# A change to a kernel

A Trainium2 kernel in raw Bass for eight cores. Each change is traced through the code before it is run; then its result is given, and at the end why.

## The inputs

From the reference program:

~~~python
kernel_name = 'mk_hybrid_d2_jaxref_r8_7bf472'
~~~

The reference program's inputs, by name, type and shape, before any split over the cores:

~~~text
L0_attn_a_hidden_states: float32 [4, 512, 256]
L0_attn_a_in_proj_w: float32 [512, 256]
L0_attn_a_gate_proj_w: float32 [512, 256]
L0_attn_a_out_proj_w: float32 [256, 512]
L0_attn_a_conv_weight: float32 [512, 4]
L0_attn_a_conv_bias: float32 [512]
L0_attn_a_dt_w: float32 [8, 64]
L0_attn_a_dt_b: float32 [8]
L0_attn_a_A_log: float32 [8, 64]
L0_attn_a_B: float32 [8, 64]
L0_attn_a_C: float32 [8, 64]
L0_attn_a_D: float32 [8, 64]
L0_attn_b_Wq: float32 [256, 256]
L0_attn_b_Wk: float32 [64, 256]
L0_attn_b_Wv: float32 [64, 256]
L0_attn_b_memory: float32 [64, 64]
L0_attn_b_memory_norm: float32 [64, 1]
L0_attn_b_memory_weight: float32 [1]
L0_ffn_SU_ug: float32 [256]
L0_ffn_SU_dp: float32 [1024]
L0_ffn_Wscale_ug: float32 [2048]
L0_ffn_Wscale_dp: float32 [256]
L0_ffn_W_up: float32 [1024, 256]
L0_ffn_W_gate: float32 [1024, 256]
L0_ffn_W_down: float32 [256, 1024]
L1_attn_a_W_c: float32 [256, 64]
L1_attn_a_b_c: float32 [64]
L1_attn_a_W_d: float32 [64, 768]
L1_attn_a_b_d: float32 [768]
L1_attn_a_W_o: float32 [256, 256]
L1_attn_a_b_o: float32 [256]
L1_attn_b_w_attn: float32 [256, 288]
L1_attn_b_w_out: float32 [256, 256]
L1_ffn_ln1_w: float32 [256]
L1_ffn_ln2_w: float32 [256]
L1_ffn_Wq: float32 [256, 256]
L1_ffn_Wk: float32 [256, 256]
L1_ffn_Wv: float32 [256, 256]
L1_ffn_Wo: float32 [256, 256]
L1_ffn_A: float32 [256, 16]
L1_ffn_B: float32 [16, 1024]
L1_ffn_W_in_base: float32 [1024, 256]
L1_ffn_W_up_base: float32 [1024, 256]
L1_ffn_W_down: float32 [256, 1024]
~~~

## The kernel

This version passes the check below. Parts that the changes do not touch are left out, as marked.

~~~python
from contextlib import ExitStack
import concourse.bass as bass
from concourse import mybir
P = 128
F32 = mybir.dt.float32
BF16 = mybir.dt.bfloat16
ALU = mybir.AluOpType
ACT = mybir.ActivationFunctionType
AX = mybir.AxisListType
CORES = 8
SEQS, T, D = 4, 512, 256
SHARERS = CORES // SEQS
TT = T // P
HALVES = 2
H = T // HALVES
HT = H // P
DK = D // P
INNER = 512
CT = INNER // P
TAPS = 4
# ... lines 21 to 25 left out
HEADS = 16
# ... lines 27 to 38 left out
MIXED = ["ssm", "ffn", "local", "ffn", "latent", "modulated", "shared", "modulated"]
LAST = len(MIXED) - 1
# ... lines 41 to 45 left out
    def next(self, key, by=1):
        self.count += by
        self.values[key] = self.count
        return self.sem, by
    def at(self, key):
        return self.sem, self.values.get(key, 1)
class Bank:
    def __init__(self, tensor, filled, act, dve):
        self.t, self.filled, self.act, self.dve = tensor, filled, act, dve
        self.fills = {"act": 0, "dve": 0}
        self.last = None
    def wait_free(self, pe):
        if self.last:
            pe.wait_ge((self.act if self.last == "act" else self.dve).sem, self.fills[self.last])
    def will_drain(self, engine):
        self.fills[engine] += 1
        self.last = engine
    def fill(self, key, engine):
        self.will_drain(engine)
        return self.filled.next(key)
# ... lines 66 to 70 left out
    kind = MIXED[l]
# ... lines 72 to 81 left out
    kind = MIXED[l]
# ... lines 83 to 121 left out
    return next((a, b) for a, b in SPANS if a <= n < b)
# ... lines 123 to 127 left out
def first_half_ahead():
    def parts(s, what, *names):
        return [(name, 2, s, what) for name in names or LEVELS]
    def early(a, b):
        return [("early", n) for n in range(a, b) if split(n)]
    return [("nT", 1, 0), ("hid", 1, 0, 0), ("nT", 1, 1), ("fold_down", 2), ("hid", 1, 0, 1), ("fold_down", 3), ("hid", 1, 0, 2),
            ("wo_a",), ("hid", 1, 0, 3), ("hid", 1, 1, 0), ("down", 1, 0), ("hid", 1, 1, 1), ("added", 1, 0), ("stats", 2, 0),
            ("norm", 2, 0), ("hid", 1, 1, 2), ("nT", 2, 0), ("projection", 2, 0, "k"), ("projection", 2, 0, "q"),
            *parts(0, "k", "rest"), *parts(0, "q", "rest"), ("hid", 1, 1, 3), *parts(0, "k", "second", "parted"),
            *parts(0, "q", "second", "parted"), ("values", 2, 0), *[("elu", 2, 0, i) for i in range(ELU_PARTS)],
            ("down", 1, 1), ("added", 1, 1), ("stats", 2, 1), *early(0, 1), ("norm", 2, 1), *early(1, 4), ("nT", 2, 1),
            ("projection", 2, 1, "k"), *early(4, 5), *parts(1, "k", "rest"), ("projection", 2, 1, "q"), *early(5, 6),
# ... lines 140 to 146 stand in the diff
    later = {}
    gaps = {}
    def spread_out(stages, a, b, weights=WORK):
        total = sum(weight(x, weights) for x in stages)
# ... lines 151 to 162 left out
    early, late2 = cut(2, 0, 3)
    spread_out(early, 2 * (FIRST[2, 1, 0] + 2), 2 * (FIRST[2, 1, 0] + 16))
    spread_out(onward(4, 0), 2 * (FIRST[4, 1, 0] + 2), 2 * (FIRST[5, 0, 0] - LEAD))
    early, late4 = cut(4, 1, 6)
    spread_out(early, 2 * (FIRST[5, 0, 0] + 2), 2 * (FIRST[5, 0, 0] + 14))
    between, late5 = cut(5, 0, 8)
    early, late5 = late5[:3], late5[3:]
# ... lines 170 to 172 left out
    after = {0: merged(late2, onward(2, 1), 7), 1: merged(late4, between, 0),
             2: merged(late5, onward(5, 1), 4),
             3: merged(late6, onward(6, 1), 4),
             4: [("hT", LAST, 0), ("rank", LAST, 0)] + hidden_stages(LAST, 0) + [("store",)]}
# ... lines 177 to 213 left out
    ring, drained = {}, [-3, -2, -1]
# ... lines 215 to 217 left out
        ring[key], drained[i] = i, until
    for n, stage in enumerate(PLAN):
        name, *args = stage
        m, at = rows_of(stage), 10 * n
# ... lines 222 to 255 left out
def build(nc, d, out, values):
    with ExitStack() as ctx:
# ... lines 258 to 279 left out
        conv_w = sb("conv_w", [P, CT, TAPS])
        ssm_vec = sb("ssm_vec", [P, 5, CT])
# ... lines 282 to 308 left out
        ssm_in, at = cut(small, 0, [P, DK, INNER])
        ssm_gate, at = cut(small, at, [P, DK, INNER])
        ssm_out, at = cut(small, at, [P, CT, D])
        loc_q, at = cut(small, at, [P, DK, D])
        loc_kv, at = cut(small, at, [P, DK, 2, 64])
        loc_mem, at = cut(small, at, [P, DK, 4 * 65])
        mod_qkv, at = cut(small, 0, [P, DK, 3 * D])
        mod_b, at = cut(small, at, [P, FF])
        lat_vb, at = cut(small, at, [P, D])
        lat_ob, at = cut(small, at, [P, D])
        sh_q, at = cut(wide[:, 0, :], 0, [P, DK, 2, D])
        sh_o, at = cut(wide[:, 0, :], at, [P, DK, D])
        sh_k, at = cut(wide[:, 0, :], at, [P, DK, 2, P])
        sh_v, at = cut(wide[:, 0, :], at, [P, DK, 16])
        sh_rot, at = cut(wide[:, 0, :], at, [P, 2, T])
        x_own, at = cut(wide[:, 0, :], at, [P, HT, D])
        nrm_own, at = cut(wide[:, 0, :], at, [P, HT, D])
        nT_own, at = cut(wide[:, 0, :], at, [P, DK, H])
        modT, at = cut(wide[:, 0, :], at, [RANK, H])
        rankT, at = cut(wide[:, 0, :], at, [P, HALVES, H])
        x = sb("x", [P, TT, D])
        nrm = sb("nrm", [P, TT, D])
        nT = sb("nT", [P, DK, T])
# ... lines 332 to 347 left out
        exact = sb("exact", [P, 2, T])
        rest = sb("rest", [P, 2, T])
        part = sb("part", [P, 4, 3, T], BF16)
        probs = sb("probs", [P, 2, 4, H])
# ... lines 352 to 355 left out
        oT = sb("oT", [P, 2, H])
        recip = sb("recip", [P, HT, 4])
        hT = sb("hT", [P, DK, T])
        rotated = hT[:, 0, :]
# ... lines 360 to 366 stand in the diff
        sa, at = cut(q_all, at, [P, 2, T])
        su, at = cut(q_all, at, [P, 2, T])
        comb, at = cut(q_all, at, [P, CT, T])
        ss = silu_g[:, 0, :]
# ... lines 371 to 374 left out
        stage_ug, at = cut(k_all, 0, [P, 2, DK * FF])
        stage_ug = stage_ug.rearrange("p w (k f) -> p w k f", k=DK)
        stage_down, at = cut(k_all, at, [P, FJ, D])
        stage_wo, at = cut(k_all, at, [P, DK, D])
        had, at = cut(k_all, at, [P, P])
        had_minus, at = cut(k_all, at, [P, P])
        ff_out, at = cut(k_all, at, [P, D])
# ... lines 382 to 388 stand in the diff
        ssm_w_in = signal("ssm_w_in")
        ssm_gate_in = signal("ssm_gate_in")
        late_in = signal("late_in")
# ... lines 392 to 394 left out
        vec_in = signal("vec_in")
        first_in = signal("first_in")
        fold_in = signal("fold_in")
# ... lines 398 to 425 left out
        conv_tap = signal("conv_tap")
        skipped = signal("skipped")
        zeros_set = signal("zeros_set")
        ssm_x = signal("ssm_x")
        ssm_dve = signal("ssm_dve")
# ... lines 431 to 444 left out
        def ring(*key):
            return single[RING[key]]
        def tiles(s):
            return slice(HT * s, HT * s + HT)
        def tokens(s):
            return slice(H * s, H * s + H)
# ... lines 451 to 470 left out
        def stack(engine, l, s, what, level):
# ... lines 472 to 482 left out
            for r, term in enumerate(TERMS8 if kind == "local" else TERMS16):
# ... lines 484 to 487 left out
                src = part[0:rows_in(l, what), n, level, 0:columns_in(l, what)]
                if what == "k" and kind in ("local", "shared"):
                    dst = keys_of(l)[rows, 0:8, tokens(s)]
                elif what == "k":
                    dst = keys_of(l)[rows, :, tokens(s)]
                elif kind == "local":
                    dst = q_pairs[s][rows, :, :]
                else:
                    dst = q_alone[s][rows, :, :]
                sig = pool_stacked if on_pool(s, what, level) else stacked[s][what]
                engine.dma_start(dst, src).then_inc(*sig.next(l, 16))
        def on_pool(s, what, level):
            return what == "k" and s == 1 and level in POOL_LEVELS
        def wait_stacked(engine, l, s, what):
# ... lines 502 to 508 stand in the diff
                def product(dst, pairs):
                    for i, (w, v) in enumerate(pairs):
                        last = nc.tensor.matmul(dst, w, v, start=i == 0, stop=i == len(pairs) - 1)
                    return last
                def to_channels(b, src, t0):
                    for c in range(DK):
                        for t in range(HT):
                            last = nc.tensor.transpose(by_half(b)[:, c, t * P:t * P + P],
                                                       src[:, t0 + t, c * P:c * P + P], ident[:, :])
                    return last
                def nT_(l, s):
# ... lines 520 to 527 left out
                    to_channels(b, nrm, HT * s).then_inc(*b.fill(("nT", l, s), "act"))
                def nT_own_():
                    b = ring("nT_own")
                    b.wait_free(pe)
                    pe.wait_ge(*own_ready.at(HALVES - 1))
                    to_channels(b, nrm_own, 0).then_inc(*b.fill("nT_own", "act"))
                def hT_(l, s):
# ... lines 535 to 538 left out
                    to_channels(b, heads_out, HT * s).then_inc(*b.fill(("hT", l, s), "act"))
                def latent_c(l, s):
                    b = ring("c", l, s)
                    pe.wait_ge(*resident.at("all"))
                    pe.wait_ge(*ring("nT", l, s).act.at(("nT", l, s)))
                    b.wait_free(pe)
                    product(b.t[:, 0:H], [(lat_c[:, k, :], nT[:, k, tokens(s)]) for k in range(DK)])\
                        .then_inc(*b.fill(("c", l, s), "dve"))
                def projection(l, s, what):
                    kind = MIXED[l]
                    if kind == "shared":
                        pe.wait_ge(*shared_in.at("all"))
                    if kind == "modulated":
                        pe.wait_ge(*scaled.at("all"))
                    own = l == LAST and what == "q"
                    src, cols = (nT_own, slice(0, H)) if own else (nT, tokens(s))
# ... lines 555 to 558 left out
                    else:
                        pe.wait_ge(*ring("nT", l, s).act.at(("nT", l, s)))
                    if kind == "local":
                        pe.wait_ge(*first_in.at("all"))
                    if kind == "shared":
# ... lines 564 to 569 left out
                        last.then_inc(*b.fill(("proj", l, s, what), "dve"))
# ... lines 571 to 573 left out
                    for c in range(DK):
                        o = (what == "k") * D + c * P
                        dst = by_half(b)[:, c, :]
# ... lines 577 to 587 left out
                def values_of(l, s):
# ... lines 589 to 591 left out
                    for t in range(HT):
                        ts = slice((HT * s + t) * P, (HT * s + t + 1) * P)
                        dst = by_half(b)[:, t, :]
# ... lines 595 to 630 left out
                def early_scores(m):
# ... lines 632 to 651 left out
                def scores(n):
# ... lines 653 to 672 left out
                    last.then_inc(*b.fill(("scores", n), "act"))
                def values_product(n):
# ... lines 675 to 685 left out
                    pe.wait_ge(*score[n % 2].act.at(("exp", n)))
# ... lines 687 to 693 left out
                def turn_out(q):
                    b = ring("turned", q)
                    b.wait_free(pe)
                    pe.wait_ge(*pv.act.at(q))
                    for t in range(HT):
                        last = nc.tensor.transpose(b.t[:, t * P:t * P + P], oT[:, q % 2, t * P:t * P + P], ident[:, :])
                    last.then_inc(*b.fill(("turned", q), "dve"))
                def out_product(l, s):
# ... lines 702 to 708 left out
                    last.then_inc(*b.fill(("out", l, s), "dve"))
                def mlp_input(l, s):
                    return (nT_own, slice(0, H)) if l == LAST else (nT, tokens(s))
                def rank(l, s):
                    src, cols = mlp_input(l, s)
# ... lines 714 to 716 left out
                    product(b.t[0:RANK, H:2 * H], [(mod_a[:, k, :], src[:, k, cols]) for k in range(DK)])
                    pe.wait_ge(*ring("hT", l, s).act.at(("hT", l, s)))
                    product(b.t[0:RANK, 0:H], [(mod_oa[:, k, :], hT[:, k, tokens(s)]) for k in range(DK)])\
                        .then_inc(*b.fill(("rank", l, s), "dve"))
                def hid(l, s, j):
                    kind = MIXED[l]
                    i = int(kind == "modulated")
                    src, cols = mlp_input(l, s)
                    if j == 0:
# ... lines 726 to 734 stand in the diff
                        o = slice((2 * j + c) * P, (2 * j + c + 1) * P)
                        ts = slice(c * H, c * H + H)
                        product(b.t[:, 1, ts], [(up_w[i][:, k, o], src[:, k, cols]) for k in range(DK)])
                    for c in range(2):
                        o = slice((2 * j + c) * P, (2 * j + c + 1) * P)
                        ts = slice(c * H, c * H + H)
                        for k in range(DK):
                            last = nc.tensor.matmul(b.t[:, 0, ts], gate_w[i][:, k, o], src[:, k, cols], start=k == 0,
                                                    stop=kind != "modulated" and k == DK - 1)
                        if kind == "modulated":
                            if j == 0 and c == 0:
                                pe.wait_ge(*ring("rank", l, s).dve.at(("rank", l, s)))
                            last = nc.tensor.matmul(b.t[:, 0, ts], mod_b[:, o], rankT[:, s, :], start=False, stop=True)
                    last.then_inc(*b.fill(("hid", l, s, j), "dve"))
                def down(l, s):
# ... lines 750 to 752 left out
                    if not i:
                        pe.wait_ge(*down_folded.at("down"))
                    for t in range(HT):
                        for j in range(FJ):
                            if t == 0 and j % 2 == 0:
                                pe.wait_ge(*score[HIDS[l, s, j // 2] % 2].dve.at(("hid", l, s, j // 2)))
                            last = nc.tensor.matmul(by_half(b)[:, t, :], hidden[s][:, j, t * P:t * P + P],
                                                    down_w[i][:, j, :], start=j == 0, stop=j == FJ - 1)
                    last.then_inc(*b.fill(("down", l, s), "dve"))
                def fold_wide(i):
                    w, k, n = folds[i]
                    b, cols = fold_bank(i), slice(n * T, n * T + T)
                    b.wait_free(pe)
                    product(b.t[:, :], [(had[:, :], stage_ug[:, w, 0, cols]),
                                        ((had, had_minus)[k][:, :], stage_ug[:, w, 1, cols])])\
                        .then_inc(*b.fill(("fold", i), "act"))
                def fold_down(i):
                    b = ring("fold_down", i)
                    b.wait_free(pe)
                    pe.wait_ge(*butterfly.at("down"))
                    nc.tensor.matmul(b.t[:, :], had[:, :], down_w[0][:, 2 * i:2 * i + 2, :].rearrange("p j d -> p (j d)"),
                                     start=True, stop=True).then_inc(*b.fill(("fold_down", i), "dve"))
                def wo_a():
                    b = ring("wo_a")
                    pe.wait_ge(*wo_in.at("all"))
                    b.wait_free(pe)
                    for k in range(DK):
# ... lines 780 to 800 stand in the diff
                    def to_dt(c):
                        b = single[0]
                        if c == 0:
                            b.wait_free(pe)
                        pe.wait_ge(*ssm_x.at(c))
                        last = nc.tensor.matmul(b.t[0:SSM_HEADS, :], dt_w[:, c, :], sx[:, c, :],
                                                start=c == 0, stop=c == CT - 1)
                        if c == CT - 1:
                            last.then_inc(*b.fill("dt", "dve"))
                    pe.wait_ge(*ssm_gate_in.at("all"))
# ... lines 811 to 826 stand in the diff
                    def to_heads(c):
                        b = single[1 + c % 2]
                        b.wait_free(pe)
                        nc.tensor.matmul(b.t[:, :], spread[:, c, :], dt8, start=True, stop=True)\
                            .then_inc(*b.fill(("dtc", c), "dve"))
                    def to_out(c):
                        if c == 0:
                            out_bank.wait_free(pe)
                        pe.wait_ge(*comb_ready.at(c))
                        for t in range(TT):
                            last = nc.tensor.matmul(out_bank.t[:, t // 2, t % 2 * D:t % 2 * D + D], comb[:, c, t * P:t * P + P],
                                                    ssm_out[:, c, :], start=c == 0 and t % 2 == 0, stop=c == CT - 1 and t % 2 == 1)
                            if c == CT - 1 and t % 2 == 1:
# ... lines 840 to 857 stand in the diff
                        m = rows_of(stage)
                        if name == "step" and real(args[0]):
                            scores(args[0])
                        if m is not None:
# ... lines 862 to 866 left out
                            values_product(n)
                    if peaks_at(stage) is not None:
                        turn_peaks(peaks_at(stage))
                    if turned_at(stage) is not None:
# ... lines 871 to 877 stand in the diff
            def _(dve):
                def link(ins):
                    ins.then_inc(*dve_link.next("link"))
# ... lines 881 to 884 left out
                def var(l, s):
# ... lines 886 to 889 left out
                    if l == 1:
                        b = score[0]
                        dve.wait_ge(*b.filled.at(("out", 0, s)))
# ... lines 893 to 906 left out
                def norm(l, s):
                    dve.wait_ge(*rstd_ready.at((l, s)))
                    if l:
                        dve.wait_ge(*ring("nT", l - 1, s).filled.at(("nT", l - 1, s)))
# ... lines 911 to 929 left out
                def rotate_shared(l, s, what):
# ... lines 931 to 937 left out
                    src = [b.t[:, k, 0:c].rearrange("p (c t) -> p c t", c=heads) for k in range(2)]
                    if i in rest_from:
                        dve.wait_ge(*part_ready.at(rest_from[i]))
                    dve.wait_ge(*shared_in.at("all"))
# ... lines 942 to 948 left out
                def left_over(l, s, what):
# ... lines 950 to 965 left out
                    if MIXED[l] == "latent":
                        for k in range(DK):
                            cols = slice(k * H, k * H + H)
# ... lines 969 to 978 left out
                def elu(l, s, i):
# ... lines 980 to 988 left out
                    elif i < ELU_PARTS - 1:
                        n = T // (ELU_PARTS - 3)
                        cols = slice((i - 2) * n, (i - 1) * n)
# ... lines 992 to 1037 left out
                def early_peaks_of(m):
# ... lines 1039 to 1043 left out
                def finish_quad(q):
# ... lines 1045 to 1056 left out
                    if kind == "local" and j == QUADS - 1:
                        cols = slice(g * P, g * P + P)
                        link(nc.vector.scalar_tensor_tensor(x[:, tiles(s), cols], heads_out[:, tiles(s), cols], mem_w[:, 1:2],
                                                            x[:, tiles(s), cols], ALU.mult, ALU.add))
                def add_out(l, s):
                    b = ring("out", l, s)
                    dve.wait_ge(*b.filled.at(("out", l, s)))
                    drain(b, nc.vector.tensor_tensor(x[:, tiles(s), :], x[:, tiles(s), :], by_half(b), ALU.add))
# ... lines 1065 to 1068 left out
                def rank(l, s):
                    b = ring("rank", l, s)
                    dve.wait_ge(*mod_done.at((l, s)))
                    dve.wait_ge(*rank_blank.at("rank"))
                    nc.vector.scalar_tensor_tensor(rankT[0:RANK, s, :], b.t[0:RANK, H:2 * H], 0.1, modT[:, :],
                                                   ALU.mult, ALU.mult).then_inc(*b.dve.next(("rank", l, s)))
                def hid(l, s, j):
# ... lines 1076 to 1078 left out
                    gate = silu_g[:, n % 2, :]
                    link(nc.vector.scalar_tensor_tensor(gate, gate, 1.0, b.t[:, 0, :], ALU.add, ALU.mult))
                    if MIXED[l] == "ffn":
# ... lines 1082 to 1086 left out
                        last.then_inc(*b.dve.next(("hid", l, s, j)))
                        return
                    nc.vector.scalar_tensor_tensor(hidden[s][:, 2 * j:2 * j + 2, :].rearrange("p j t -> p (j t)"),
                                                   b.t[:, 1, :], 0.5, gate, ALU.mult, ALU.mult)\
                        .then_inc(*b.dve.next(("hid", l, s, j)))
                def added(l, s):
                    b = ring("down", l, s)
                    dve.wait_ge(*b.filled.at(("down", l, s)))
                    dst = x_own[:, :, :] if l == LAST else x[:, tiles(s), :]
                    drain(b, nc.vector.tensor_tensor(dst, dst, by_half(b), ALU.add), ("down", l, s))
                def wo_a():
                    b = ring("wo_a")
                    dve.wait_ge(*b.filled.at("oa"))
                    drain(b, nc.vector.tensor_copy(mod_oa[:, :, :], b.t[:, 0:DK * RANK].rearrange("p (k r) -> p k r", k=DK)), "oa")
                    dve.wait_ge(*mod_in.at("all"))
# ... lines 1102 to 1104 left out
                def fold_down(i):
                    b = ring("fold_down", i)
                    dve.wait_ge(*b.filled.at(("fold_down", i)))
                    for j in range(2 * i, 2 * i + 2):
                        last = nc.vector.scalar_tensor_tensor(down_w[0][:, j, :], b.t[:, j % 2 * D:j % 2 * D + D],
                                                              ff_sign[:, DK + j:DK + j + 1], ff_out[:, :], ALU.mult, ALU.mult)
                    last.then_inc(*b.dve.next(("fold_down", i)))
                    dve.wait_ge(b.dve.sem, b.dve.count)
                    if i == 3:
                        pv.will_drain("dve")
                        dve.wait_ge(*pv.act.at(("fold", len(folds) - 1)))
                        nc.vector.memset(pv.t[:, :], 0.0).then_inc(*pv.dve.next("zeros"))
                        dve.wait_ge(*pv.dve.at("zeros"))
                        dve.wait_ge(*prep_act.at("memory"))
# ... lines 1119 to 1139 stand in the diff
                    b = single[0]
                    z, r, e, u = soft[:, 0, :], soft[:, 1, :], soft2[:, 0, :], soft2[:, 1, :]
                    dve.wait_ge(*b.filled.at("dt"))
                    link(nc.vector.tensor_scalar(r, b.t[0:SSM_HEADS, :], dt_b[:, :], 0.0, op0=ALU.add, op1=ALU.max))
                    nc.vector.scalar_tensor_tensor(z, r, -2.0, b.t[0:SSM_HEADS, :], ALU.mult, ALU.add).then_inc(*b.dve.next("dt"))
                    dve.wait_ge(*sign_in.at("all"))
                    nc.vector.tensor_scalar(ff_sign[:, 0:DK], ff_sign[:, 0:DK], 1.0 / 16, None, op0=ALU.mult)
                    nc.vector.tensor_scalar(ff_sign[:, DK:], ff_sign[:, DK:], 1.0 / 32, None, op0=ALU.mult)
                    nc.vector.tensor_scalar(had_minus[:, :], had[:, :], -1.0, None, op0=ALU.mult).then_inc(*ssm_dve.next("signs"))
                    dve.wait_ge(*ssm_act.at("e"))
                    nc.vector.tensor_scalar(u, e, 1.0, None, op0=ALU.add).then_inc(*ssm_dve.next("u"))
                    dve.wait_ge(*ssm_dve.at("u"))
# ... lines 1152 to 1154 left out
                    nc.vector.tensor_tensor(dt8, r, z, ALU.add).then_inc(*dt_ready.next(l))
                    dve.wait_ge(*dt_ready.at(l))
                    for c in range(CT):
                        b = single[1 + c % 2]
                        dve.wait_ge(*decays.at(c))
                        drain(b, nc.vector.scalar_tensor_tensor(su[:, c % 2, :], b.t[:, :], ssm_vec[:, 2, c:c + 1],
# ... lines 1161 to 1164 left out
                        link(nc.vector.scalar_tensor_tensor(y, ss, ssm_vec[:, 3, c:c + 1], y, ALU.mult, ALU.add))
                        dve.wait_ge(*score[c // 2].act.at(("gates", c // 2)))
                        nc.vector.scalar_tensor_tensor(y, sg[:, c, :], 1.0, y, ALU.add, ALU.mult).then_inc(*comb_ready.next(c))
                        dve.wait_ge(*comb_ready.at(c))
                    dve.wait_ge(*scale_in.at("all"))
                    link(nc.vector.tensor_scalar(ff_scale[:, 1, :], ff_scale[:, 1, :], 0.5, None, op0=ALU.mult))
                    link(nc.vector.tensor_tensor(ff_scale[:, 0, :], ff_scale[:, 0, :], ff_scale[:, 1, :], ALU.mult))
                stacked_from = {}
                rest_from = {}
# ... lines 1174 to 1180 stand in the diff
                    if m is not None:
                        row_peaks(m, 0)
                        row_peaks(m, 1)
                    if turned_at(stage) is not None:
# ... lines 1185 to 1188 left out
            def _(act):
                def evacuate(b, key, dst):
                    act.wait_ge(*b.filled.at(key))
                    nc.scalar.activation(dst, by_half(b), ACT.Copy).then_inc(*b.act.next(key))
                def first(l, s, what):
# ... lines 1194 to 1201 left out
                    act.wait_ge(*b.filled.at(("proj", l, s, what)))
                    if elu_input(l, what):
                        nc.scalar.activation(part[:, n, 0, :], b.t[:, :], ACT.Copy)
                        nc.scalar.activation(exact[:, s, :], b.t[:, :], ACT.Copy).then_inc(*b.act.next(("proj", l, s, what)))
                    elif kind == "latent":
                        for k in range(DK):
                            cols = slice(k * H, k * H + H)
                            last = nc.scalar.activation(part[:, n, 0, cols], b.t[:, cols], ACT.Identity,
                                                        bias=lat_db[:, i * DK + k:i * DK + k + 1])
# ... lines 1211 to 1219 left out
                def elu(l, s, i):
# ... lines 1221 to 1223 left out
                    nc.scalar.activation(sigma[:, :, :], sigma[:, :, :], ACT.Tanh, scale=0.5).then_inc(*sigma_act.next((l, s)))
                def values_of(l, s):
# ... lines 1226 to 1229 left out
                    act.wait_ge(*b.filled.at(("v", l, s)))
                    act.wait_ge(*ones_set.at("ones"))
                    vt, vs = by_half(b), values_at(l)[:, tiles(s), :, :]
                    if kind == "local":
                        dst, src = vs[:, :, 0:8, 0:8], vt[:, :, 0:64].rearrange("p t (h d) -> p t h d", h=8)
                    elif kind == "shared":
                        dst, src = vs[:, :, 0, 0:16], vt[:, :, 0:16]
                    else:
                        dst, src = vs[:, :, :, 0:16], vt.rearrange("p t (h d) -> p t h d", h=HEADS)
                    nc.scalar.activation(dst, src, ACT.Copy).then_inc(*b.act.next(("v", l, s)))
                def step(n):
# ... lines 1241 to 1243 left out
                    act.wait_ge(*b.filled.at(("scores", n)))
# ... lines 1245 to 1247 left out
                    nc.scalar.activation(probs[:, n % 2, :, q0:],
                                         b.t[:, :, :].rearrange("p a (b t) -> p (a b) t", b=2)[:, :, q0:], ACT.Exp,
                                         scale=(8.0 if MIXED[l] == "local" else 16.0) ** -0.5)\
                        .then_inc(*b.act.next(("exp", n)))
                def peaks_out(q):
                    b = ring("peaks", q)
                    act.wait_ge(*b.filled.at(("peaks", q)))
# ... lines 1255 to 1259 left out
                def out_quad(q):
                    l, s, g, j = QUAD_LIST[q]
                    act.wait_ge(*pv_done.at(4 * q + last_tile(l, s)))
                    if q >= 2:
                        act.wait_ge(*ring("turned", q - 2).filled.at(("turned", q - 2)))
                    nc.scalar.activation(oT[:, q % 2, :], pv.t[:, 0:H], ACT.Copy).then_inc(*pv.act.next(q))
                def hid(l, s, j):
                    n = HIDS[l, s, j]
                    b = score[n % 2]
                    act.wait_ge(*b.filled.at(("hid", l, s, j)))
                    if n >= 2:
                        before = [key for key, m in HIDS.items() if m == n - 2][0]
                        act.wait_ge(*b.dve.at(("hid", *before)))
                    if MIXED[l] == "ffn":
                        for c in range(2):
                            ts = slice(c * H, c * H + H)
                            last = nc.scalar.activation(silu_g[:, n % 2, ts], b.t[:, 0, ts], ACT.Tanh,
                                                        scale=ff_scale[:, 1, 2 * j + c:2 * j + c + 1])
                        last.then_inc(*silu_done.next(n))
                        return
                    nc.scalar.activation(silu_g[:, n % 2, :], b.t[:, 0, :], ACT.Tanh, scale=0.5).then_inc(*silu_done.next(n))
                def rank(l, s):
                    b = ring("rank", l, s)
                    act.wait_ge(*b.filled.at(("rank", l, s)))
                    nc.scalar.activation(modT[:, :], b.t[0:RANK, 0:H], ACT.Tanh).then_inc(*mod_done.next((l, s)))
                def fold_wide(i):
                    w, k, n = folds[i]
                    b = fold_bank(i)
# ... lines 1288 to 1305 stand in the diff
                            .then_inc(*skipped.next(c))
                    def gates(i):
                        b = score[i]
                        act.wait_ge(*b.filled.at(("gates", i)))
                        nc.scalar.activation(sg[:, 2 * i:2 * i + 2, :], b.t[:, :, :], ACT.Tanh, scale=0.5)\
                            .then_inc(*b.act.next(("gates", i)))
                    def decays_of(c):
                        b = single[1 + c % 2]
                        act.wait_ge(*b.filled.at(("dtc", c)))
                        if c >= 2:
# ... lines 1316 to 1333 stand in the diff
                    act.wait_ge(*single[0].dve.at("dt"))
                    nc.scalar.activation(e, z, ACT.Exp, bias=dt_b[:, :]).then_inc(*ssm_act.next("e"))
                    act.wait_ge(*ones_set.at("ones"))
                    nc.scalar.activation(blank[:, :], values_[0][:, 0, 0, 0:1], ACT.Ln).then_inc(*ssm_act.next("table"))
                    act.wait_ge(*ssm_act.at("table"))
                    act.wait_ge(*ssm_dve.at("u"))
                    nc.scalar.activation(z, u, ACT.Ln).then_inc(*ssm_act.next("ln"))
# ... lines 1341 to 1357 stand in the diff
                stages = {"nT": lambda l, s: evacuate(ring("nT", l, s), ("nT", l, s), nT[:, :, tokens(s)]),
# ... lines 1359 to 1365 stand in the diff
                        step(args[0])
                    if name == "step_on" and args[0] % 4 == 0 and in_span(args[0], args[0] - 1):
                        out_quad(args[0] // 4 - 1)
                    if name == "last_quad":
# ... lines 1370 to 1375 left out
            def _(pool):
# ... lines 1377 to 1413 left out
                def prepare():
                    pool.wait_ge(*down_in.at("all"))
                    src, dst = stage_down, down_w[0]
                    for bit in (1, 2, 4):
                        for d in range(2):
                            cols = slice(d * P, d * P + P)
                            a, b = (v[:, :, cols].rearrange("p (a two b) d -> p two a b d", two=2, b=bit) for v in (src, dst))
                            combine([a[:, 0], a[:, 1]], [b[:, 0], b[:, 1]], "down")
                        src, dst = dst, src
                def scale_mod(n):
                    wt, i = ((gate_w[1], 1), (up_w[1], 1), (mod_qkv, 0))[n // DK]
                    k = n % DK
                    pool.wait_ge(*(mod_in if i else small_in).at("all"))
                    alone(scaled, "all", nc.gpsimd.tensor_scalar, wt[:, k, :], wt[:, k, :], mod_ln[:, i, k:k + 1], None,
                          op0=ALU.mult)
# ... lines 1429 to 1567 left out
        "ssm_in": tiles(get(m, "in_proj_w").T), "ssm_gate": tiles(get(m, "gate_proj_w").T),
# ... lines 1569 to 1601 left out
    for core in range(CORES):
# ... lines 1603 to 1621 left out
~~~

## The check

Each version is built for the chip and then run in the instruction-level simulator with its race detector on. The run must end, and the outputs must be finite and agree with the reference within bounds. A version can fail by a data race, a semaphore race, a deadlock, NaN or inf, wrong values, a read of memory that it has not written, or a refusal by the build. The simulator fills memory that was never written with NaN and refuses most reads of bytes that still belong to an earlier tile. The race detector takes semaphore waits and drains, with what follows from them, as order. Queue order serves between TensorE's matmuls and transposes, except in the row-tile case below; on another engine it does not order a compute instruction's write after an earlier compute instruction's read, whatever the distance. It also counts as data races, when nothing orders them, two engines on one PSUM bank and 32-partition quadrant, reads included; two matmuls from different row tiles of one tiling mode into one bank and quadrant; and two Pool instructions in which different Q7 cores both read or both write the same 16 partitions, the cores being counted from each operand's start partition. A wait on an engine's compute instruction covers its earlier compute instructions. Most reads of SBUF or PSUM bytes last written under another tensor's name are refused, padding included.

## Change 1, to the kernel above

~~~diff
--- before.py
+++ after.py
@@ -140,7 +140,7 @@
             *parts(1, "k", "second", "parted"), ("memory", 2, 0), *early(6, 8), *parts(1, "q"), ("values", 2, 1)]
 def make_plan():
     plan = [(name, 0, s) for s in range(HALVES) for name in ("stats", "norm")]
-    plan += [("nT", 0, s) for s in range(HALVES)] + [("ssm", 0)]
+    plan += [(name, 0, s) for s in range(HALVES) for name in ("nT", "conv")] + [("ssm", 0)]
     plan += [(name, 1, s) for name in ("stats", "norm") for s in range(HALVES)]
     plan += [("fold_down", i) for i in range(HALVES)]
     plan += first_half_ahead()
@@ -360,7 +360,6 @@
         sigma = hT[:, 1, :].rearrange("p (c t) -> p c t", c=DK)
         spread = part[0:SSM_HEADS, :, :, :].rearrange("p a b t -> p (a b t)")[:, 0:2 * CT * P].bitcast(F32)
         spread = spread.rearrange("p (c t) -> p c t", c=CT)
-        conv = exact
         q_all = stacks[:, 0:2, :].rearrange("p a n -> p (a n)")
         sx, at = cut(q_all, 0, [P, CT, T])
         sg, at = cut(q_all, at, [P, CT, T])
@@ -382,7 +381,11 @@
         score = [bank(f"score{i}", [P, 2, T]) for i in range(2)]
         single = [bank(f"row{i}", [P, T]) for i in range(3)]
         pv = bank("pv", [P, T])
-        conv_banks = [(b, b.t[:, :]) for b in single] + [(score[1], score[1].t[:, 1, :])]
+        def conv_bank(s, c):
+            if s == 0:
+                return score[1], score[1].t[:, c // 2, c % 2 * H:c % 2 * H + H]
+            b = [*single, pv][c]
+            return b, b.t[:, 0:H + TAPS - 1]
         def fold_bank(n):
             return (single[0], pv)[n % 2]
         x_in = [signal(f"x_in{s}") for s in range(HALVES)]
@@ -502,7 +505,7 @@
             engine.wait_ge(*stacked[s][what].at(l))
             if any(on_pool(s, what, level) for level in range(3)):
                 engine.wait_ge(*pool_stacked.at(l))
-        folds = [(w, k, n) for w in range(2) for k in range(DK) for n in range(2)]
+        folds = [(w, k, n) for n in range(2) for w in range(2) for k in range(DK)]
         with nc.Block() as block:
             @block.tensor
             def _(pe):
@@ -726,9 +729,10 @@
                         if kind == "modulated":
                             pe.wait_ge(*scaled.at("all"))
                         else:
-                            for u in range(len(folds) - 2, len(folds)):
-                                pe.wait_ge(*fold_bank(u).act.at(("fold", u)))
                             pe.wait_ge(*ring("nT", l, s).act.at(("nT", l, s)))
+                    if kind == "ffn":
+                        for u in range(4 * (j // 2) + 2, 4 * (j // 2) + 4):
+                            pe.wait_ge(*fold_bank(u).act.at(("fold", u)))
                     b = score[HIDS[l, s, j] % 2]
                     b.wait_free(pe)
                     for c in range(2):
@@ -780,21 +784,21 @@
                         last = product(b.t[:, k * RANK:k * RANK + RANK],
                                        [(stage_wo[:, k2, k * P:k * P + P], mod_a[:, k2, :]) for k2 in range(DK)])
                     last.then_inc(*b.fill("oa", "dve"))
+                def conv(l, s):
+                    if s == 0:
+                        pe.wait_ge(*ssm_w_in.at("all"))
+                    pe.wait_ge(*ring("nT", l, s).act.at(("nT", l, s)))
+                    cols = slice(s * (H - TAPS + 1), T if s else H)
+                    for c in range(CT):
+                        b, dst = conv_bank(s, c)
+                        if s:
+                            b.wait_free(pe)
+                        product(dst, [(ssm_in[:, k, c * P:c * P + P], nT[:, k, cols]) for k in range(DK)])\
+                            .then_inc(*b.fill(("conv", s, c), "dve"))
                 def ssm(l):
-                    pe.wait_ge(*ssm_w_in.at("all"))
-                    for s in range(HALVES):
-                        pe.wait_ge(*ring("nT", l, s).act.at(("nT", l, s)))
-                        for c in range(CT):
-                            b, dst = conv_banks[c]
-                            if s == 0:
-                                b.wait_free(pe)
-                            last = product(dst[:, tokens(s)], [(ssm_in[:, k, c * P:c * P + P], nT[:, k, tokens(s)]) for k in range(DK)])
-                            if s == HALVES - 1:
-                                last.then_inc(*b.fill(("ssm_x", c), "dve"))
                     def gate(c):
                         b = score[c // 2]
-                        if c != 2:
-                            b.wait_free(pe)
+                        b.wait_free(pe)
                         last = product(b.t[:, c % 2, :], [(ssm_gate[:, k, c * P:c * P + P], nT[:, k, :]) for k in range(DK)])
                         if c % 2:
                             last.then_inc(*b.fill(("gates", c // 2), "act"))
@@ -811,16 +815,12 @@
                     gate(0)
                     pe.wait_ge(*vec_in.at("vec"))
                     to_dt(0)
-                    gate(1)
                     to_dt(1)
-                    gate(2)
                     to_dt(2)
                     to_dt(3)
+                    gate(1)
+                    gate(2)
                     gate(3)
-                    pe.wait_ge(*fold_in.at("all"))
-                    pe.wait_ge(*ssm_dve.at("signs"))
-                    fold_wide(0)
-                    fold_wide(1)
                     pe.wait_ge(*late_in.at("all"))
                     pe.wait_ge(*dt_ready.at(l))
                     out_bank = score[0]
@@ -840,18 +840,20 @@
                                 last.then_inc(*out_bank.fill(("out", l, t // 2), "dve"))
                     to_heads(0)
                     to_heads(1)
+                    pe.wait_ge(*fold_in.at("all"))
+                    pe.wait_ge(*ssm_dve.at("signs"))
+                    fold_wide(0)
+                    to_heads(2)
+                    fold_wide(1)
+                    to_heads(3)
+                    to_out(0)
                     fold_wide(2)
+                    to_out(1)
                     fold_wide(3)
-                    to_heads(2)
-                    to_out(0)
-                    fold_wide(4)
-                    to_heads(3)
-                    to_out(1)
-                    fold_wide(5)
                     to_out(2)
                     to_out(3)
-                    fold_wide(6)
-                    fold_wide(7)
+                    for u in range(4, len(folds)):
+                        fold_wide(u)
                 for stage in PLAN:
                     name, *args = stage
                     if name in ("ahead", "step"):
@@ -871,7 +873,7 @@
                         turn_out(turned_at(stage))
                     stages = {"ssm": ssm, "nT": nT_, "nT_own": nT_own_, "c": latent_c, "projection": projection,
                               "values": values_of, "memory": memory, "hT": hT_, "out": out_product, "rank": rank,
-                              "hid": hid, "down": down, "early": early_scores, "fold_down": fold_down, "wo_a": wo_a}
+                              "hid": hid, "down": down, "early": early_scores, "fold_down": fold_down, "wo_a": wo_a, "conv": conv}
                     if name in stages:
                         stages[name](*args)
             @block.vector
@@ -1119,21 +1121,26 @@
                         link(nc.vector.tensor_scalar(mem_w[:, 0:1], mem_w[:, 0:1], 0.5, 0.5, op0=ALU.mult, op1=ALU.add))
                         nc.vector.tensor_scalar(mem_w[:, 1:2], mem_w[:, 0:1], -1.0, 1.0, op0=ALU.mult, op1=ALU.add)\
                             .then_inc(*down_folded.next("down"))
-                def ssm(l):
-                    dve.wait_ge(*vec_in.at("vec"))
-                    nc.vector.tensor_scalar(ssm_vec[:, 3:5, :], ssm_vec[:, 3:5, :], 0.5, None, op0=ALU.mult)\
-                        .then_inc(*ssm_dve.next("halved"))
+                def conv(l, s):
+                    if s == 0:
+                        dve.wait_ge(*vec_in.at("vec"))
+                        nc.vector.tensor_scalar(ssm_vec[:, 3:5, :], ssm_vec[:, 3:5, :], 0.5, None, op0=ALU.mult)\
+                            .then_inc(*ssm_dve.next("halved"))
                     for c in range(CT):
-                        dve.wait_ge(*conv_tap.at(c))
-                        b, v = conv_banks[c]
-                        y = conv[:, c % 2, :]
+                        dve.wait_ge(*conv_tap.at((s, c)))
+                        b, v = conv_bank(s, c)
+                        y = sx[:, c, tokens(s)]
                         for k in range(TAPS - 2, -1, -1):
                             d = TAPS - 1 - k
-                            last = nc.vector.scalar_tensor_tensor(y[:, d:], v[:, 0:T - d], conv_w[:, c, k:k + 1], y[:, d:],
-                                                                  ALU.mult, ALU.add)
+                            if s == 0:
+                                dst, src = y[:, d:], v[:, 0:H - d]
+                            else:
+                                dst, src = y, v[:, TAPS - 1 - d:TAPS - 1 - d + H]
+                            last = nc.vector.scalar_tensor_tensor(dst, src, conv_w[:, c, k:k + 1], dst, ALU.mult, ALU.add)
                             if k:
                                 link(last)
-                        last.then_inc(*b.dve.next(("ssm_x", c)))
+                        last.then_inc(*b.dve.next(("conv", s, c)))
+                def ssm(l):
                     dve.wait_ge(*prep_act.at("decay"))
                     nc.vector.tensor_scalar(decay[:, :], decay[:, :], -1.0, None, op0=ALU.mult)\
                         .then_inc(*ssm_dve.next("decay"))
@@ -1174,7 +1181,7 @@
                 stages = {"stats": var, "norm": norm, "rms": rms_norm, "ssm": ssm, "c": rotate, "projection": rotate_shared,
                           "rest": left_over, "parted": third, "values": latent_values, "remembered": memory_add,
                           "out": add_out, "rank": rank, "hid": hid, "added": added, "elu": elu,
-                          "early": early_peaks_of, "fold_down": fold_down, "wo_a": wo_a}
+                          "early": early_peaks_of, "fold_down": fold_down, "wo_a": wo_a, "conv": conv}
                 for stage in PLAN:
                     name, *args = stage
                     m = rows_of(stage)
@@ -1288,18 +1295,21 @@
                     act.wait_ge(*b.filled.at(("fold", i)))
                     nc.scalar.activation((up_w, gate_w)[w][0][:, k, n * T:n * T + T], b.t[:, :], ACT.Identity,
                                          scale=ff_sign[:, k:k + 1]).then_inc(*b.act.next(("fold", i)))
+                def tap(s, c):
+                    b, v = conv_bank(s, c)
+                    act.wait_ge(*b.filled.at(("conv", s, c)))
+                    nc.scalar.activation(sx[:, c, tokens(s)], v[:, s * (TAPS - 1):], ACT.Identity, bias=ssm_vec[:, 0, c:c + 1],
+                                         scale=conv_w[:, c, TAPS - 1:TAPS]).then_inc(*conv_tap.next((s, c)))
+                def conv(l, s):
+                    if s == 0:
+                        act.wait_ge(*vec_in.at("vec"))
+                        for c in range(CT):
+                            tap(s, c)
                 def ssm(l):
-                    act.wait_ge(*vec_in.at("vec"))
-                    def tap(c):
-                        b, v = conv_banks[c]
-                        act.wait_ge(*b.filled.at(("ssm_x", c)))
-                        if c >= 2:
-                            act.wait_ge(*ssm_x.at(c - 2))
-                        nc.scalar.activation(conv[:, c % 2, :], v, ACT.Identity, bias=ssm_vec[:, 0, c:c + 1],
-                                             scale=conv_w[:, c, TAPS - 1:TAPS]).then_inc(*conv_tap.next(c))
                     def to_x(c):
-                        act.wait_ge(*conv_banks[c][0].dve.at(("ssm_x", c)))
-                        nc.scalar.activation(sx[:, c, :], conv[:, c % 2, :], ACT.Silu).then_inc(*ssm_x.next(c))
+                        for s in range(HALVES):
+                            act.wait_ge(*conv_bank(s, c)[0].dve.at(("conv", s, c)))
+                        nc.scalar.activation(sx[:, c, :], sx[:, c, :], ACT.Silu).then_inc(*ssm_x.next(c))
                     def skip(c):
                         act.wait_ge(*ssm_x.at(c))
                         nc.scalar.activation(comb[:, c, :], sx[:, c, :], ACT.Identity, scale=ssm_vec[:, 4, c:c + 1])\
@@ -1316,18 +1326,16 @@
                             act.wait_ge(*comb_ready.at(c - 2))
                         nc.scalar.activation(sa[:, c % 2, :], b.t[:, :], ACT.Exp, scale=decay[:, c:c + 1])\
                             .then_inc(*decays.next(c))
-                    tap(0)
-                    tap(1)
+                    tap(1, 0)
+                    tap(1, 1)
+                    tap(1, 2)
                     to_x(0)
-                    tap(2)
+                    tap(1, 3)
+                    to_x(1)
                     act.wait_ge(*ssm_dve.at("halved"))
                     skip(0)
-                    to_x(1)
-                    tap(3)
+                    to_x(2)
                     skip(1)
-                    to_x(2)
-                    gates(0)
-                    skip(2)
                     to_x(3)
                     nc.scalar.activation(decay[:, :], ssm_vec[:, 1, :], ACT.Exp).then_inc(*prep_act.next("decay"))
                     z, e, u = soft[:, 0, :], soft2[:, 0, :], soft2[:, 1, :]
@@ -1341,17 +1349,19 @@
                     act.wait_ge(*ssm_dve.at("decay"))
                     act.wait_ge(*sign_in.at("all"))
                     nc.scalar.activation(mem_w[:, 0:1], mem_w[:, 0:1], ACT.Tanh, scale=0.5).then_inc(*prep_act.next("memory"))
+                    gates(0)
+                    skip(2)
                     decays_of(0)
                     decays_of(1)
                     skip(3)
                     act.wait_ge(*ssm_dve.at("signs"))
                     fold_wide(0)
-                    fold_wide(1)
                     gates(1)
                     decays_of(2)
+                    fold_wide(1)
+                    decays_of(3)
                     fold_wide(2)
                     fold_wide(3)
-                    decays_of(3)
                     for i in range(4, len(folds)):
                         fold_wide(i)
                 stacked_from = {}
@@ -1359,7 +1369,7 @@
                           "nT_own": lambda: evacuate(ring("nT_own"), "nT_own", nT_own[:, :, :]),
                           "hT": lambda l, s: evacuate(ring("hT", l, s), ("hT", l, s), hT[:, :, tokens(s)]),
                           "ssm": ssm, "projection": first, "second": second, "elu": elu, "values": values_of,
-                          "rank": rank, "hid": hid}
+                          "rank": rank, "hid": hid, "conv": conv}
                 for stage in PLAN:
                     name, *args = stage
                     if name == "step" and real(args[0]):
~~~

### Trace

1. The hunks in order.
 - Plan: `("nT", 0, s)` is interleaved with a new stage `("conv", 0, s)`.
 - `conv = exact` is dropped, so the convolution result goes straight into `sx`.
 - `conv_banks` becomes `conv_bank(s, c)`: half 0 sits in `score[1]`, half 1 in `row0..row2` and `pv`.
 - `folds` is reordered so that n is outermost.
 - PE `hid` waits for folds per `j // 2`.
 - PE gets `conv`; `ssm` loses its input product, and `gate(c)` always calls `wait_free`. Gates, `to_dt`, `fold_wide` and `to_heads` change places.
 - DVE gets `conv`, with keys `(s, c)` on `conv_tap` and keys `("conv", s, c)` on the bank semaphores.
 - ACT gets `tap(s, c)` and `conv`; `to_x` is in place on `sx`; gates and folds move.
 - The stage tables of all three engines gain `"conv"`.

2. Shapes of the new PSUM views. T = 512, H = 256, TAPS = 4. `score[1]` is `[P, 2, T]`; with fp32 products each `[:, a, :]` is 512 words, one 2 KiB bank. For s = 0:
 - c = 0 gets `t[:, 0, 0:256]`
 - c = 1 gets `t[:, 0, 256:512]`
 - c = 2 gets `t[:, 1, 0:256]`
 - c = 3 gets `t[:, 1, 256:512]`

 For s = 1, `cols = slice(253, 512)` is 259 columns, and `b.t[:, 0:H + TAPS - 1]` is 259 columns. The tap reads `v[:, 3:]`, 256 columns. DVE reads start at `TAPS - 1 - d` = 2, 1, 0 for d = 1, 2, 3, each 256 wide, at most column 258. For s = 0 the tap reads 256 columns and DVE reads `v[:, 0:H - d]` into `y[:, d:]`. All shapes agree and the causal indices are right.

3. Does the second `start` in one bank destroy the first sum? In bank 0 of `score[1]`, c = 0 runs k = 0 (start) and k = 1 (stop), then c = 1 starts. The Trainium skill's PSUM page says `first_mm` clears bits over the bank, not data. The c = 0 group adds nothing afterwards, so its 256 columns keep their values. Numerically this closes.

4. Is anything ordering engines on that shared bank? PE for s = 0:
 `product(dst, ...).then_inc(*b.fill(("conv", s, c), "dve"))`
 with `if s: b.wait_free(pe)` skipped. So `score[1].filled` takes one increment per c, and PE goes from c = 0 to c = 1 with no wait between. `score[1].filled` has no earlier fill in the printed lines, which would make the keys 1, 2, 3, 4.
 ACT `tap(0, 0)` does `act.wait_ge(*b.filled.at(("conv", s, c)))`, which is the c = 0 key only. It then reads `t[:, 0, 0:256]` on all 128 partitions. The c = 1 product, writing `t[:, 0, 256:512]`, is the same bank and the same four quadrants. The earlier `vec_in` wait concerns a DMA and says nothing of the c = 1 matmuls. Nothing orders the ACT read against the PE write. The skill's PSUM page states that disjoint columns of one bank still collide.

5. Does the same happen between ACT and DVE? ACT `conv` with s = 0 runs `for c in range(CT): tap(s, c)`, and each tap increments `conv_tap`. DVE waits `conv_tap.at((0, 0))`, then reads `v[:, 0:H - d]` in bank 0 for d = 1, 2, 3. ACT meanwhile goes on to `tap(0, 1)`, whose only wait is on `filled`, and reads `t[:, 0, 256:512]`. Two readers from different engines on one bank and quadrant are unordered, and the check counts reads against reads. In bank 1 the pair c = 2, c = 3 repeats both patterns. DVE on c = 0 can also meet PE on c = 1, though DVE runs behind one tap. The old `conv_banks` gave each c its own whole bank and a single fill after both halves, so this arrangement is new.

6. Half 1: `single[0..2]` and `pv` are four separate banks. `b.wait_free(pe)` covers an earlier nT drain, and each product has its own fill, tap and DVE drain. Within a bank DVE follows `conv_tap.at((1, c))`, and ACT does not return to it until later fills. No collision shows there.

7. `sx` in place: ACT tap writes `sx[:, c, tokens(s)]`, DVE waits `conv_tap`, the DVE taps are linked for k > 0, and the last increments `("conv", s, c)`. `to_x(c)` waits both halves through `conv_bank(s, c)[0].dve`, then applies Silu with identical input and output. `skip` waits `ssm_x`. The order closes.

8. Bank counters: `score[1].dve` gets four increments, against four `will_drain("dve")`; `gate(2)` waits 4 through `wait_free`, and gate 3 repeats that. `pv.dve` gets one from conv(1, 3), then "zeros", matching the later `pv.will_drain("dve")`. `single[0].dve` gets conv(1, 0), then "dt". Counts balance.

9. Deadlock of the new order? PE runs `to_dt(3)` before `gate(1)`, and ACT runs `to_x(3)`, e and ln before `gates(0)`, so `dt_ready` can come. PE then does to_heads 0 and 1, fold 0, to_heads 2. ACT does decays 0 and 1, fold 0, gates 1, decays 2, fold 1, decays 3. `to_heads(2)` needs DVE's c = 0 drain, which needs decays 0. `to_heads(3)` needs decays 1. PE issues fold 1 before to_heads 3, and ACT takes fold 1 before decays 3. `to_out(0)` needs comb 0, which needs gates 0. No cycle appears; the omitted middle lines of the DVE loop do not change in this diff.

10. Folds: with n outermost, u = 0..3 fill columns 0:512 and u = 4..7 columns 512:1024. `hid` j = 0, 1 uses channel blocks 0..3 and waits u = 2, 3; j = 2, 3 waits u = 6, 7. A wait on the last two covers earlier ACT folds. DVE's wait on fold 7 still names `pv`, since 7 is odd. This closes.

11. Weighing: shapes, values, counters and the new issue order hold. The fault is half 0's packing of two channel tiles into each bank of `score[1]`. ACT `tap(0, 0)` is released by the first increment while PE's c = 1 product writes the same bank, and ACT `tap(0, 1)` reads beside DVE's c = 0 taps. No printed wait orders either pair, on any schedule. The forecast is a race report on a PSUM bank of `score[1]`, PE against ACT being the first pair met.

Verdict before the run: it fails with a data race (chance of passing: 5 in 100).

### Result

The version failed with a data race.

~~~text
PsumBankConflict: PSUM bank conflict (core 0): Activation READ(score1) and the earlier PE WRITE(score1) both use PSUM bank 2, partitions 0-31, and nothing orders them: the earlier instruction is PE instruction #11 and engine Activation is only synchronized with PE instructions through #9.
Prior Instruction I-67 :  PE Matmult out=[dt.float32@score1_set+256:[[1024, 128], [1, 256]]] in=[dt.float32@nT_set+512:[[1024, 128], [1, 256]], dt.float32@small_set+640:[[4490, 128], [1, 128]]] start_tensor_calc=False stop_tensor_calc=True tile_size=(128, 128) tile_position=(0, 0)  update:S[score1_filled]++1
Current Instruction I-5980 : ACT Activation wait:S[score1_filled]>=1 out=[dt.float32@stacks_set:[[16384, 128], [1, 256]]] in=[dt.float32@score1_set:[[1024, 128], [1, 256]], dt.float32@ssm_vec_set:[[20, 128], [1, 1]], dt.float32@conv_w_set+3:[[16, 128], [1, 1]], 0] func=ActivationFunctionType.Identity  update:S[conv_tap]++1
~~~

## Trying a fix

Step 4 found this: the Activation read of `score1` waits `score1_filled >= 1`, covering PE through #9; PE #11 writes offset 256 in bank 2. Step 5's pairs share the cause. Half 0 needs one bank per channel tile; `score[0]` and `score[1]` together supply four.

~~~diff
--- before.py
+++ after.py
@@ -384,5 +384,5 @@
         def conv_bank(s, c):
             if s == 0:
-                return score[1], score[1].t[:, c // 2, c % 2 * H:c % 2 * H + H]
+                return score[c // 2], score[c // 2].t[:, c % 2, 0:H]
             b = [*single, pv][c]
             return b, b.t[:, 0:H + TAPS - 1]
~~~

Each half-0 product then owns a bank, where `filled` orders ACT after PE and `conv_tap` orders DVE after ACT. `gate(0)` and `gate(2)` reach `wait_free` with two DVE drains counted on each score bank object, so counts balance and no PSUM space is added. The new risk is an unseen earlier user of `score[0]` or a literal count on it. The earlier writes into `sx`, or the moved folds, may still hide a second fault in left-out lines. Chance of passing: 82 in 100.

The patched version passed the check.

The run confirms that half 0 on `score[0]` and `score[1]`, one bank per channel tile, passes with the moved gates, folds and in-place `sx`; the patched version was not run on a chip. The patch cures the fault. It gives up one freedom: PE's `gate(0)` now waits for DVE's half-0 drains of tiles 0 and 1. The forecast's earlier user or literal count, a guess at left-out lines, did not show.

## Why change 1 failed

The deciding rule is in the Trainium skill's PSUM page and in the check: two engines may not access one bank and quadrant unordered, even at disjoint columns. Before the change, each `conv_banks` entry was a whole bank, signalled once after both halves.

A chip would be exposed too: the page reports `PSUM_COLLISION` with wrong data for colliding readers. Whether these two instructions overlap there was not run.

The trace in hindsight. The forecast before the first run was right, by the right cause. Step 4 decided it, and the message bears out its key value 1, taken there from the printed lines.

Step 6's phrase that `wait_free` "covers an earlier nT drain" rests on bank assignments left out of the code.

Step 5's pair, ACT's `tap(0, 1)` beside DVE's c = 0 taps, is real by the code but is not named by the message. The patched version does not have it, since tiles 0 and 1 sit in different banks there.

The patched version keeps the in-place `sx` of step 7 and the queue order and folds of steps 9 and 10, and it passed in the simulator. Of step 8 it keeps the counts of `pv` and `single[0]`, but `score[0].dve` and `score[1].dve` now get two conv increments each, so gates 0 and 1 wait for 2 on `score[0].dve` and gates 2 and 3 for 2 on `score[1].dve`. Its pass therefore does not test the failing version's count of four.

To carry over. When a change packs several separately signalled matmul outputs into one PSUM bank, check whether the consumer released by the first signal can access that bank, in the same quadrant, while PE still writes the next output at other columns, or while another engine reads or writes there.
